# AdaLN block: chunked decayed delta-rule attention followed by a gated MLP

A Trainium2 kernel in raw Bass, and a series of changes to it. Each change is traced through the code, then its result is given.

A setup block builds decay powers and modulation rows, and begins streaming the weights through four staging buffers `wst`; ScalarE writes each slot's `w_hi` copy and VectorE's `differs` records whether it differs from the original. The main block then runs `STEPS` = 32 attention steps over 128-token tiles, alternating between two groups of two batches. Every compute engine walks one shared list, `mixed`, which interleaves the attention chain of the current step with MLP layer items of an earlier one; the first step has no MLP, so its layer items convert remaining weight slots instead. The chain inverts a triangular matrix by levels, with `turn`, `mi` and `upd` passing `inv`, `inv_t`, `mi` and the two `lv` buffers between VectorE, TensorE, ScalarE and GpSimd. Counting semaphores, most of them raised once per step or per layer item, order this work.

## The inputs

The reference program's inputs, by name, type and shape:

~~~text
L0_attn_out: float32 [4, 2048, 256]
L0_attn_Ww: float32 [256, 256]
L0_attn_Wr: float32 [256, 256]
L0_attn_decay: float32 [4]
L0_attn_log_alpha: float32 [4]
L0_ffn_w1_w: float32 [1024, 256]
L0_ffn_w1_s: float32 [1024]
L0_ffn_w2_w: float32 [1024, 256]
L0_ffn_w2_s: float32 [1024]
L0_ffn_h1_w: float32 [1024, 1024]
L0_ffn_h1_s: float32 [1024]
L0_ffn_h2_w: float32 [1024, 1024]
L0_ffn_h2_s: float32 [1024]
L0_ffn_w3_w: float32 [256, 1024]
L0_ffn_w3_s: float32 [256]
L0_c: float32 [4, 256]
L0_wmod: float32 [256, 1536]
~~~

## The kernel

This version passes the check below. Parts that the changes do not touch are left out, as marked.

~~~python
from contextlib import ExitStack
import numpy as np
import concourse.bass as bass
from concourse import mybir
F32 = mybir.dt.float32
F32R = mybir.dt.float32r
I32 = mybir.dt.int32
ACT = mybir.ActivationFunctionType
ALU = mybir.AluOpType
AX = mybir.AxisListType
P = 128
B, T, D = 4, 2048, 256
H, DH, C = 4, 64, 64
HID = 1024
KT = D // P
HK = HID // P
NB = 2
NG = B // NB
NP = NB * (H // 2)
STEPS = (T // P) * NG
TOK = NB * P
LEVELS = 6
HB = C // 2
EPS = 1e-5
# ... lines 25 to 28 left out
BLOCKS = BLK_W3 + HK * KT
SLOT = 8
SLOTS = BLOCKS // SLOT
STAGES = 4
EARLY = 2 * STAGES
CO_ID, CO_EYE = 0, P
CO_MASK = CO_EYE + HB
CO_UP = CO_MASK + LEVELS * C
CO_DIST = CO_UP + C
CO_TURN = CO_DIST + 1
CO_ROW = CO_TURN + P
CO_BLK = CO_ROW + P
CO_E = CO_BLK + 2
CO_N = CO_E + 1
# ... lines 43 to 62 left out
def selectors():
    return np.repeat(np.eye(B, dtype=np.float32), P, axis=1)
def half(k):
    return slice(C * k, C * k + C)
def adaln_block(nc, x, wts, wv, wr, wmod, cT, scales, s3, decay, const, sel, out):
    pow_dram = nc.dram_tensor("decay_powers", (H, P), F32, kind="Internal").ap()
    with ExitStack() as ctx:
        def sb(name, shape, dt=F32, c=ctx):
            return c.enter_context(nc.sbuf_tensor(name, [P] + list(shape), dt))
        def sem(name):
            return ctx.enter_context(nc.semaphore(name))
        def sems(name, n):
            return [sem(f"{name}{i}") for i in range(n)]
        duo = [ctx.enter_context(nc.psum_tensor(f"duo{i}", [P, 2, 512], F32)) for i in range(2)]
        solo = [ctx.enter_context(nc.psum_tensor(f"solo{i}", [P, 512], F32)) for i in range(2)]
        mlp = [ctx.enter_context(nc.psum_tensor(f"mlp{i}", [P, 512], F32)) for i in range(2)]
# ... lines 79 to 114 left out
        def load_slot(sp, u):
            if u >= STAGES:
                sp.wait_ge(diff_done, u - STAGES + 1)
            sp.dma_start(wst[u % STAGES][:], wts[u]).then_inc(wst_in[u % STAGES], 16)
        def high_part(act, u):
            act.wait_ge(wst_in[u % STAGES], 16 * (u // STAGES + 1))
            act.copy(w_hi[:, SLOT * u:SLOT * (u + 1), :], wst[u % STAGES][:].rearrange("p (b n) -> p b n", n=P)).then_inc(hi_done, 1)
        def differs(dve, u):
            dve.wait_ge(hi_done, u + 1)
            if u > 0:
                dve.wait_ge(diff_done, u)
            dve.scalar_tensor_tensor(diff[:], wst[u % STAGES][:], 1.0,
                                     w_hi[:, SLOT * u:SLOT * (u + 1), :].bitcast(F32).rearrange("p b n -> p (b n)"),
                                     ALU.mult, ALU.not_equal, accum_out=slot_diff[:, u:u + 1]).then_inc(diff_done, 1)
        with ExitStack() as tmp:
# ... lines 130 to 137 left out
            NPAIR = H // 2
# ... lines 139 to 144 left out
            DEC_PAIR, DEC_ALL, DEC_ALPHA = slice(0, NPAIR), slice(NPAIR, NPAIR + H), slice(NPAIR + H, NPAIR + H + NPAIR)
            with nc.Block() as block:
                @block.sync
                def _(sp):
                    sp.dma_start(dec[:], decay).then_inc(decay_in, 16)
                    sp.dma_start(con[:], const).then_inc(const_in, 16)
                    sp.dma_start(xin[:], x[0:NB, 0:P, :].rearrange("b p d -> p b d")).then_inc(x_in, 16)
                    sp.dma_start(wst[0][:], wts[0]).then_inc(wst_in[0], 16)
                    sp.wait_ge(pow_row, 1)
                    sp.dma_start(pow_dram, pow_row_sb[0:H, :]).then_inc(pow_out, 16)
                    sp.dma_start(wst[1][:], wts[1]).then_inc(wst_in[1], 16)
                    sp.wait_ge(pow_out, 16)
                    for c in range(2):
                        shifted = bass.AP(pow_dram.tensor, pow_dram.offset, [[1, C], [P, H], [1, C]])
                        sp.dma_start(hank[half(c)], shifted).then_inc(pow_in, 16)
                    for s in range(2, STAGES):
                        sp.dma_start(wst[s][:], wts[s]).then_inc(wst_in[s], 16)
                    for u in range(STAGES, EARLY + STAGES):
                        load_slot(sp, u)
                @block.scalar
                def _(act):
                    for dst, src in ((cT_sb[:], cT), (wmod_sb[:], wmod)):
                        act.dma_start(dst, src).then_inc(c_in, 16)
                    for dst, src in ((s3_sb[0:B], s3), (sel_sb[0:B], sel.rearrange("b (a p) -> b a p", p=P)), (scale_sb[:], scales),
                                     (wv_sb[:], wv), (wr_sb[:], wr)):
                        act.dma_start(dst, src).then_inc(small_in, 16)
                    act.wait_ge(c_in, 2 * 16)
                    act.activation(scT[:], cT_sb[:], ACT.Silu).then_inc(silu_done, 1)
                    for u in range(EARLY // 2):
                        high_part(act, u)
                    for b in range(B):
                        act.wait_ge(mod_spread, b + 1)
                        act.copy(mods[:, b, 0:2, :], duo[b % 2][:, 0, :].rearrange("p (k d) -> p k d", k=2)).then_inc(spread[0], 1)
                        high_part(act, EARLY // 2 + b)
                @block.gpsimd
                def _(pool):
                    pool.wait_ge(decay_in, 16)
                    pool.wait_ge(const_in, 16)
                    pool.tensor_scalar(edec[:, 0:NPAIR + H], dec[:, 0:NPAIR + H], -1.0, None, ALU.mult).then_inc(pool_done, 1)
                    pool.tensor_copy(edec[:, DEC_ALPHA], dec[:, DEC_ALPHA]).then_inc(pool_done, 1)
                    pool.memset(chunk_decay[:], float(C)).then_inc(pool_done, 1)
                    pool.wait_ge(pool_done, 3)
                    pool.tensor_tensor(gam[:], con[:, CO_E:CO_E + 1].to_broadcast([P, 2 * NPAIR + H]), edec[:], ALU.pow).then_inc(exp_ready, 1)
                    pool.wait_ge(gamma_ready, 1)
                    pool.tensor_tensor(powers[:], gam[:, DEC_ALL], con[:, CO_DIST:CO_DIST + 1].to_broadcast([P, H]), ALU.pow).then_inc(pow_ready, 1)
                    pool.tensor_tensor(chunk_decay[:], gam[:, DEC_PAIR], chunk_decay[:], ALU.pow)
                    pool.memset(minus_half[:], -0.5)
                    for g in range(NG):
                        pool.memset(state[g][:], 0.0)
                        pool.memset(rT[g][:], 0.0)
                        pool.memset(last[g][0:1], 0.0)
                @block.vector
                def _(dve):
                    dve.wait_ge(exp_ready, 1)
                    dve.tensor_scalar(gam[:, 0:NPAIR + H], gam[:, 0:NPAIR + H], 1.0, None, ALU.add).then_inc(gamma_mid, 1)
                    dve.wait_ge(gamma_mid, 1)
                    dve.reciprocal(gam[:, 0:NPAIR + H], gam[:, 0:NPAIR + H]).then_inc(gamma_ready, 1)
                    dve.wait_ge(pow_turned, 1)
                    dve.tensor_copy(pow_row_sb[0:H, :], solo[1][0:H, 0:P]).then_inc(pow_row, 1)
                    def tables():
                        dve.wait_ge(pow_full, 2)
                        near_pow = solo[0][:, 0:H * C].rearrange("p (k n) -> p k n", n=C)
                        for k in range(LEVELS):
                            m = con[:, CO_MASK + k * C:CO_MASK + (k + 1) * C]
                            dve.tensor_tensor(level_mask[:, k].rearrange("p e q n -> p (e q) n"), near_pow, m.unsqueeze(1).to_broadcast([P, H, C]), ALU.mult)
                        up = con[:, CO_UP:CO_UP + C].unsqueeze(1).to_broadcast([P, NPAIR, C])
                        for e in range(2):
                            for b in range(NB):
                                dve.tensor_tensor(intra_mask[:, e, b], near_pow[:, e * NPAIR:(e + 1) * NPAIR, :], up, ALU.mult)
                            dve.tensor_copy(tail_decay[:].rearrange("p (q e) -> p e q", e=2)[:, e, :], near_pow[:, e * NPAIR:(e + 1) * NPAIR, C - 1])
                            for c in range(2):
                                row_pow = solo[1][half(e), e * NPAIR * C:(e + 1) * NPAIR * C].rearrange("p (q n) -> p q n", n=C)
                                dve.tensor_copy(head_decay[half(e), :, c, :], row_pow)
                    def modulation():
                        lo_bank, mid_bank, hi_bank = duo[0][0:B, 0, :], duo[0][0:B, 1, :], duo[1][0:B, 0, :]
                        dve.wait_ge(mod_full, 1)
                        dve.tensor_copy(row[0:B, 0, :], lo_bank[:, 0:D])
                        dve.tensor_scalar(row[0:B, 1, :], lo_bank[:, D:2 * D], 1.0, None, ALU.add)
                        dve.tensor_copy(row[0:B, 2, :], mid_bank[:, 0:D])
                        dve.tensor_copy(row[0:B, 3, :], hi_bank[:, D:2 * D]).then_inc(row_done, 1)
                        g = row[0:B, 2:4, :]
                        dve.wait_ge(row_done, 1)
                        dve.tensor_scalar(sgn[0:B], g, 0.0, 2.0, ALU.is_ge, ALU.mult)
                        dve.scalar_tensor_tensor(mag[0:B], g, -1.0, g, ALU.mult, ALU.max).then_inc(gate_done, 1)
                        dve.wait_ge(gate_done, 1)
                        dve.tensor_scalar(sgn[0:B], sgn[0:B], -1.0, None, ALU.add)
                        dve.tensor_scalar(mag[0:B], mag[0:B], 0.25, None, ALU.max).then_inc(gate_done, 1)
                        dve.wait_ge(gate_done, 2)
                        dve.tensor_tensor(g, mag[0:B], sgn[0:B], ALU.mult).then_inc(gate_done, 1)
                        dve.wait_ge(gate_done, 3)
                        dve.wait_ge(small_in, 5 * 16)
                        dve.tensor_tensor(row[0:B, 3, :], row[0:B, 3, :], s3_sb[0:B, :], ALU.mult).then_inc(gate_done, 1)
                        dve.wait_ge(col_full, 1)
                        for k in range(KT):
                            dve.tensor_copy(sbm[:, k, :], mlp[0][:, B * k:B * k + B])
                            dve.tensor_scalar(cb1[:, k, :], mlp[0][:, B * (KT + k):B * (KT + k + 1)], 1.0, None, ALU.add)
                    for u in range(2):
                        differs(dve, u)
                    modulation()
                    for u in range(2, EARLY // 2):
                        differs(dve, u)
                    tables()
                    for b in range(B):
                        dve.wait_ge(mod_spread, b + 1)
                        dve.tensor_copy(mods[:, b, 2:4, :], duo[b % 2][:, 1, :].rearrange("p (k d) -> p k d", k=2)).then_inc(spread[1], 1)
                        differs(dve, EARLY // 2 + b)
                    for h in range(NPAIR):
                        dve.tensor_scalar(wr_sb[:, h, :], wr_sb[:, h, :], gam[:, NPAIR + H + h:NPAIR + H + h + 1], None, ALU.mult)
                @block.tensor
                def _(pe):
                    pe.wait_ge(pow_ready, 1)
                    pe.transpose(solo[1][0:H, 0:P], powers[:], con[:, CO_ID:CO_ID + P]).then_inc(pow_turned, 1)
                    pe.wait_ge(silu_done, 1)
                    for i, bank in enumerate((duo[0][0:B, 0, :], duo[0][0:B, 1, :], duo[1][0:B, 0, :])):
                        for k in range(KT):
                            mm = pe.matmul(bank, scT[:, k, :], wmod_sb[:, k, 2 * D * i:2 * D * (i + 1)], start=k == 0, stop=k == KT - 1)
                    mm.then_inc(mod_full, 1)
                    for q in range(2 * KT):
                        for k in range(KT):
                            mm = pe.matmul(mlp[0][:, B * q:B * q + B], wmod_sb[:, k, 3 * D + q * P:3 * D + (q + 1) * P],
                                           scT[:, k, :], start=k == 0, stop=k == KT - 1)
                    mm.then_inc(col_full, 1)
                    pe.wait_ge(pow_in, 32)
                    flat = hank[:].rearrange("p h n -> p (h n)")
                    pe.matmul(solo[0][:, 0:H * C], con[:, CO_TURN:CO_TURN + P], flat, start=True, stop=True).then_inc(pow_full, 1)
                    pe.matmul(solo[1][:, 0:H * C], con[:, CO_ROW:CO_ROW + P], flat, start=True, stop=True).then_inc(pow_full, 1)
                    pe.wait_ge(gate_done, 4)
                    for b in range(B):
                        if b >= 2:
                            for i in range(2):
                                pe.wait_ge(spread[i], b - 1)
                        for i in range(2):
                            mm = pe.matmul(duo[b % 2][:, i, :], sel_sb[0:B, b, :], row[0:B, 2 * i:2 * i + 2, :].rearrange("p k d -> p (k d)"),
                                           start=True, stop=True)
                        mm.then_inc(mod_spread, 1)
        main(nc, ctx, sb, sem, sems, locals())
def main(nc, ctx, sb, sem, sems, env):
# ... lines 282 to 286 left out
    x_in, const_in, diff_done, flag_col, flag_row, flag_max, flag_set, load_slot, high_part, differs = (env[k] for k in (
        "x_in", "const_in", "diff_done", "flag_col", "flag_row", "flag_max", "flag_set", "load_slot", "high_part", "differs"))
    ident = con[:, CO_ID:CO_ID + P]
    st1 = sb("st1", [NB, 6])
    mv1 = sb("mv1", [NB, 2])
# ... lines 292 to 307 left out
    near = lv[0][:].rearrange("p e q n -> p (e q) n")
    inv = sb("inv", [2 * NP, HB])
    inv_t = sb("inv_t", [2 * NP, HB])
    invT = sb("invT", [2, NP, C])
    mi = sb("mi", [2 * NP, HB])
    vn = sb("vn", [NP, 2, DH])
    o_state = sb("o_state", [NP, P])
    oT = sb("oT", [NP, P])
    x1 = [sb(f"x1_{i}", [NB, D]) for i in range(2)]
    st2 = sb("st2", [NB, 6])
    mv2 = sb("mv2", [NB, 2])
    ve2 = sb("ve2", [NB])
    rstd2 = sb("rstd2", [NB])
    xn2 = sb("xn2", [NB, D])
    h2 = sb("h2", [KT, NB, P])
    xh = sb("xh", [KT, TOK], F32R)
    xl = sb("xl", [KT, TOK], F32R)
    gate = [sb(f"gate{i}", [TOK]) for i in range(2)]
    full = [sb(f"full{i}", [TOK]) for i in range(2)]
    y = sb("y", [NB, D])
    unused = sb("unused", [1])
    w_full = sb("w_full", [SLOT, P])
    ln1_stats, ln1_mv, ln1_ve, ln1_rstd = sem("ln1_stats"), sem("ln1_mv"), sem("ln1_ve"), sem("ln1_rstd")
    h_mid, h_ready, sq_ready, ss_ready = sem("h_mid"), sem("h_ready"), sem("sq_ready"), sem("ss_ready")
    ss_floor, rinv_ready, r_ready, gah_ready, base_ready = (sem(k) for k in (
        "ss_floor", "rinv_ready", "r_ready", "gah_ready", "base_ready"))
    hT_full, hT_ready, rT_full, rT_carry, rT_ready = (sem(k) for k in ("hT_full", "hT_ready", "rT_full", "rT_carry", "rT_ready"))
    v_full, v_ready, kg_ready = sem("v_full"), sem("v_ready"), sem("kg_ready")
    keys_in, last_in = sem("keys_in"), sem("last_in")
    gram_full, intra_ready, rg_ready = sem("gram_full"), sem("intra_ready"), sem("rg_ready")
    near_ready, gram_ready, silu_loaded = sems("near_ready", 2), sems("gram_ready", 2), sem("silu_loaded")
    inv_sum, inv_ready, inv_t_ready, invT_ready = sem("inv_sum"), sems("inv_ready", LEVELS), sems("inv_t_ready", LEVELS), sem("invT_ready")
    diag_ready = sem("diag_ready")
    lv_ready, mi_full, mi_ready, upd_full = (sems(k, LEVELS) for k in ("lv_ready", "mi_full", "mi_ready", "upd_full"))
    pred_full, u_ready, vn_full, vn_ready, ds_full, state_ready = (sems(k, 2) for k in (
        "pred_full", "u_ready", "vn_full", "vn_ready", "ds_full", "state_ready"))
    o_state_ready, oT_ready, ao_full, ao_scaled, x1_ready = sem("o_state_ready"), sem("oT_ready"), sem("ao_full"), sem("ao_scaled"), sem("x1_ready")
    ln2_stats, ln2_mv, ln2_ve, ln2_rstd, xn2_ready = (sem(k) for k in (
        "ln2_stats", "ln2_mv", "ln2_ve", "ln2_rstd", "xn2_ready"))
    h2T_full, h2_ready, xh_ready, xl_ready = sem("h2T_full"), sem("h2_ready"), sem("xh_ready"), sem("xl_ready")
    l_full, l_act, l_ready = sems("l_full", 3), sems("l_act", 3), sems("l_ready", 3)
    prod_ready, l1_hi = sem("prod_ready"), sem("l1_hi")
    y_full, y_mid, y_ready = sems("y_full", NB), sems("y_mid", NB), sem("y_ready")
    y_out = sem("y_out")
    w_in = sem("w_in")
    y_half = sems("y_half", NB)
    layers = [(name, m) for name in ("l1", "l2", "l3") for m in range(HK)]
    chain = [(name, k) for k in range(1, LEVELS) for name in ("mi", "upd")]
    chain += [(name, c) for c in range(2) for name in ("pred", "new", "state")] + [("attn_out", 0)]
    mixed = [("start", 0), ("y", 0), ("ln2", 0), ("y", 1), ("values", 0), ("gram", 0), ("keys", 0)]
    FILL = {("mi", 1): 3, ("upd", 1): 1, ("mi", 2): 2, ("upd", 2): 2, ("pred", 0): 0}
    next_layer = iter(layers)
    for k, item in enumerate(chain):
        fill = FILL.get(item, 1)
        mixed += [next(next_layer) for _ in range(fill)] + [item]
    mixed += list(next_layer) + [("norm2", 0)]
    def put_after(item, *new):
        at = mixed.index(item) + 1
        mixed[at:at] = new
    put_after(("l1", 1), ("turn", 0))
    put_after(("upd", 2), ("intra", 0))
    for k in range(1, LEVELS - 1):
        put_after(("upd", k), ("turn", k))
    next_norm = {("turn", 2): "stats", ("turn", 3): "norm", ("turn", 4): "unit"}
    slot_at = {layers[(len(layers) - 4) * i // (SLOTS - EARLY)]: EARLY + i for i in range(SLOTS - EARLY)}
    def walk(part, now_on, pre=None, split=None):
        has_att, has_mlp, has_y, has_next = now_on
        for name, k in mixed:
            if name == "y":
                if has_y:
                    part(name, k)
            elif name in ("l1", "l2", "l3", "ln2"):
                if has_mlp:
                    part(name, k)
                elif has_att and split and (name, k) in slot_at:
                    split(slot_at[name, k])
            elif has_att:
                part(name, k)
            if has_next and pre and (name, k) in next_norm:
                pre(next_norm[name, k])
    ALL = (True, True, True, True)
    def first_step(step):
        step(0, 0, 0, (True, False, False, True))
    def run(eng, step):
        step(1, 1, 0, (True, True, False, True))
        step(2, 0, 1, ALL)
        with eng.Fori(2, STEPS // 2) as i:
            step(2 * i - 1, 1, i - 1, ALL)
            step(2 * i, 0, i, ALL)
        step(STEPS - 1, 1, STEPS // 2 - 1, (True, True, True, False))
        step(STEPS, 0, STEPS // 2, (False, True, True, False))
        step(STEPS + 1, 1, STEPS // 2, (False, False, True, False))
    def after(eng, semaphore, value):
        if not isinstance(value, int) or value > 0:
            eng.wait_ge(semaphore, value)
    def tokens(dram, g, t):
        rows = slice(t * P, (t + 1) * P) if isinstance(t, int) else bass.ds(t * P, P)
        return dram[g * NB:(g + 1) * NB, rows, :].rearrange("b p d -> p b d")
    def pairs(ap):
        return ap.rearrange("p (q n) -> p q n", q=NP)
    def grams(e):
        return duo[1][:, e, 0:NP * (C + 1)].rearrange("p (q n) -> p q n", n=C + 1)
    def nth(n, k):
        return HK * n - (HK - 1 - k)
    blocks = [(q, c, e) for q in range(NP) for c, e in ((0, 0), (1, 1), (0, 1), (1, 0))]
    quarters = [(e, q, c, i) for e in range(2) for q in range(NP) for c in range(2) for i in range(2)]
    def quarter(c, i):
        return slice(C * c + HB * i, C * c + HB * i + HB)
    def of_head(ap):
        return ap.rearrange("p (k n) -> p k n", n=HB)
    pair_of = [(b, hp) for b in range(NB) for hp in range(H // 2)]
    UNITS = 3 * HK + 2 * NB
    unit = {key: u for u, key in enumerate(layers)} | {("y", b): 3 * HK + 2 * b for b in range(NB)}
    def units_done(m, u):
        return UNITS * m - (UNITS - 1 - u)
    with nc.Block() as block:
        @block.sync
        def _(sp):
            def load(parts):
                for dst, blk, count in parts:
                    sp.dma_start(w_full[:, dst:dst + count, :],
                                 wts[blk // SLOT].rearrange("p (b n) -> p b n", n=P)[:, blk % SLOT:blk % SLOT + count, :]).then_inc(w_in, 32 // len(parts))
            def load_layers(m):
                for k in range(HK):
                    if k == 0:
                        after(sp, y_full[NB - 1], m - 1)
                    else:
                        sp.wait_ge(l_full[0], nth(m, k - 1))
                    load([(KT * i, w + KT * k, KT) for i, w in enumerate((BLK_W1, BLK_W2))])
# ... lines 437 to 443 left out
            def load_last(m):
                for k in range(NB):
                    if k == 0:
                        sp.wait_ge(l_full[2], nth(m, HK - 1))
                    else:
                        sp.wait_ge(y_full[k - 1], m)
                    load([(0, BLK_W3, SLOT)])
                    sp.wait_ge(y_half[k], m)
                    load([(0, BLK_W3 + SLOT, SLOT)])
            def program(general):
                run(sp, lambda *args: step(general, *args))
            kg_rows = kg[:].rearrange("p (b q) e d -> p b (q e d)", b=NB)
            def keys(g):
                sp.dma_start(kg_rows[1:P], r[0:P - 1]).then_inc(keys_in, 16)
                sp.dma_start(kg_rows[0:1], last[g][0:1]).then_inc(keys_in, 16)
            def last_token(n, g):
                sp.wait_ge(kg_ready, n + 1)
                sp.dma_start(last[g][0:1], r[P - 1:P]).then_inc(last_in, 16)
            def step(general, n, g, t, now_on):
                has_att, has_mlp, has_y, has_next = now_on
# ... lines 464 to 492 left out
        def _(pool):
            def rsqrt(dst, src, done):
                pool.tensor_tensor(dst[:], src[:], minus_half[:, 0:src.shape[1]], ALU.pow).then_inc(done, 1)
            def pre(name, nxt):
                if name == "stats":
                    pool.wait_ge(ln1_ve, nxt)
                    rsqrt(rstd1, ve1, ln1_rstd)
                if name == "norm":
                    pool.wait_ge(ss_floor, nxt)
                    rsqrt(rinv, ssm, rinv_ready)
            def residual(g, nxt, now):
                pool.wait_ge(h_ready, nxt)
                pool.tensor_tensor(gah[:], h[:], ga[:, g * NB:(g + 1) * NB, :], ALU.mult).then_inc(gah_ready, 1)
                pool.wait_ge(gah_ready, nxt)
                if now is not None:
                    pool.wait_ge(x1_ready, now)
                pool.tensor_tensor(base[:], xin[:], gah[:], ALU.add).then_inc(base_ready, 1)
            def step(n, g, t, now_on):
                now, has_next = n + 1, now_on[3]
                def part(name, k):
                    if name == "start":
                        pool.wait_ge(rT_ready, now)
                        pool.tensor_tensor(rg[:].rearrange("p (b q) n -> p b q n", b=NB),
                                           rT[g][:, :, 1:P + 1].rearrange("p (b q) n -> p b q n", b=NB),
                                           head_decay[:].rearrange("p q c n -> p q (c n)").unsqueeze(1).to_broadcast([P, NB, H // 2, P]),
                                           ALU.mult).then_inc(rg_ready, 1)
                    if name == "gram" or (name == "mi" and k < LEVELS - 1):
                        level = k + 1
                        if level == 2:
                            pool.wait_ge(inv_sum, now)
                        if level >= 3:
                            pool.wait_ge(mi_full[level - 2], now)
                        for e in range(2):
                            if level == 1:
                                pool.wait_ge(gram_ready[e], now)
                            ins = pool.tensor_tensor(lv[level % 2][:, e].rearrange("p (b q) n -> p b (q n)", b=NB),
                                                     gram[:, e].rearrange("p (b q) n -> p b (q n)", b=NB),
                                                     level_mask[:, level, e].rearrange("p q n -> p (q n)").unsqueeze(1).to_broadcast([P, NB, P]), ALU.mult)
                        ins.then_inc(lv_ready[level], 1)
                    if name == "attn_out":
                        pool.wait_ge(ln2_ve, now)
                        rsqrt(rstd2, ve2, ln2_rstd)
                        if has_next:
                            residual(1 - g, n + 2, now)
                walk(part, now_on, lambda name: pre(name, n + 2))
            pre("stats", 1)
            pre("norm", 1)
            residual(0, 1, None)
            first_step(step)
            run(pool, step)
        @block.scalar
        def _(act):
            def step(n, g, t, now_on):
                now = n + 1
                def part(name, k):
                    if name == "start":
                        act.wait_ge(hT_full, now)
                        act.copy(hT[:].rearrange("p k b n -> p (k b n)"), duo[0][:, 0, :]).then_inc(hT_ready, 1)
                    if name == "values":
                        act.wait_ge(v_full, now)
                        act.copy(v[:].rearrange("p b n -> p (b n)"), solo[0][:]).then_inc(v_ready, 1)
                    if name == "gram":
                        act.wait_ge(gram_full, now)
                        for e in range(2):
                            if e == 1:
                                act.wait_ge(near_ready[0], now)
                            act.copy(gram[:, e], grams(e)[:, :, 0:C]).then_inc(gram_ready[e], 1)
                    if name == "mi":
                        act.wait_ge(mi_full[k], now)
                        act.copy(mi[:].rearrange("p k n -> p (k n)"), duo[0][:, 0, 0:2 * NP * HB]).then_inc(mi_ready[k], 1)
                    if name == "upd" and k == LEVELS - 1:
                        act.wait_ge(inv_t_ready[k - 1], now)
                        for i in range(2):
                            ins = act.activation(invT[:].rearrange("p e q n -> p (e q) n")[:, :, HB * i:HB * (i + 1)], inv_t[:],
                                                 ACT.Identity, scale=con[:, CO_BLK + i:CO_BLK + i + 1])
                        ins.then_inc(diag_ready, 1)
                        act.wait_ge(diag_ready, now)
                        act.wait_ge(upd_full[k], now)
                        for c in range(2):
                            ins = act.activation(invT[quarter(c, 0)].rearrange("p e q n -> p (e q) n")[:, :, HB:C],
                                                 of_head(duo[0][quarter(c, 0), 1, 0:2 * NP * HB]), ACT.Copy, scale=-1.0)
                        ins.then_inc(invT_ready, 1)
                    if name == "new":
                        act.wait_ge(vn_full[k], now)
                        act.copy(vn[half(k)].rearrange("p q e n -> p (q e n)"), solo[1][half(k), :]).then_inc(vn_ready[k], 1)
                    if name == "state" and k == 1:
                        act.wait_ge(ds_full[1], now)
                        act.copy(o_state[:].rearrange("p q n -> p (q n)"), duo[0][:, 1, :]).then_inc(o_state_ready, 1)
                    if name == "ln2":
                        act.wait_ge(h2T_full, n)
                        for kt in range(KT):
                            for b in range(NB):
                                ins = act.activation(h2[:, kt, b, :], solo[1][:, (kt * NB + b) * P:(kt * NB + b + 1) * P], ACT.Identity,
                                                     bias=sbm[:, kt, (1 - g) * NB + b:(1 - g) * NB + b + 1],
                                                     scale=cb1[:, kt, (1 - g) * NB + b:(1 - g) * NB + b + 1])
                        ins.then_inc(h2_ready, 1)
                    if name == "norm2":
                        after(act, silu_loaded, n)
                        act.activation(unused[:], con[:, CO_E:CO_E + 1], ACT.Silu).then_inc(silu_loaded, 1)
                    if name == "l1":
                        act.wait_ge(l_full[0], nth(n, k))
                        if k >= 2:
                            act.wait_ge(prod_ready, nth(n, k - 2))
                        act.activation(gate[k % 2][:], mlp[k % 2][:, 0:TOK], ACT.Silu,
                                       scale=scale_sb[:, 0, k:k + 1]).then_inc(l_act[0], 1)
                        for j in ([k - 1] if k > 0 else []) + ([k] if k == HK - 1 else []):
                            act.wait_ge(prod_ready, nth(n, j))
                            act.copy(act_hi[0][:, j, :], full[j % 2][:]).then_inc(l1_hi, 1)
                    if name in ("l2", "l3"):
                        layer = 1 if name == "l2" else 2
                        act.wait_ge(l_full[layer], nth(n, k))
                        if k >= 2:
                            act.wait_ge(l_ready[layer], nth(n, k - 2))
                        else:
                            act.wait_ge(l_ready[layer - 1], nth(n, HK - 2 + k))
                        s = scale_sb[:, layer + 1, k:k + 1]
                        act.activation(full[k % 2][:], mlp[k % 2][:, 0:TOK], ACT.Gelu, scale=s)
                        act.activation(act_hi[layer % 2][:, k, :], mlp[k % 2][:, 0:TOK], ACT.Gelu, scale=s).then_inc(l_act[layer], 1)
                walk(part, now_on, split=lambda slot: high_part(act, slot))
            first_step(step)
            run(act, step)
        @block.vector
        def _(dve):
            def norm_stats(src, st, mv, ve, count, stats_done, mv_done, ve_done):
                for b in range(NB):
                    ins = dve.bn_stats(st[:, b, :], src[:, b, :])
                ins.then_inc(stats_done, 1)
                dve.wait_ge(const_in, 16)
                dve.wait_ge(stats_done, count)
                for b in range(NB):
                    ins = dve.bn_aggr(mv[:, b, :], st[:, b, :])
                ins.then_inc(mv_done, 1)
                dve.wait_ge(mv_done, count)
                dve.tensor_scalar(ve[:], mv[:, :, 1], EPS, None, ALU.add).then_inc(ve_done, 1)
            def pre(name, g, nxt):
# ... lines 628 to 630 left out
                if name == "norm":
                    dve.wait_ge(ln1_rstd, nxt)
                    after(dve, base_ready, nxt - 1)
                    for b in range(NB):
                        ins = dve.scalar_tensor_tensor(h[:, b, :], xin[:, b, :], mv1[:, b, 0:1], ca1[:, g * NB + b, :], ALU.subtract, ALU.mult)
                    ins.then_inc(h_mid, 1)
                    dve.wait_ge(h_mid, nxt)
                    for b in range(NB):
                        ins = dve.scalar_tensor_tensor(h[:, b, :], h[:, b, :], rstd1[:, b:b + 1], sa[:, g * NB + b, :], ALU.mult, ALU.add)
                    ins.then_inc(h_ready, 1)
                    dve.wait_ge(h_ready, nxt)
                    after(dve, last_in, 16 * (nxt - 1))
# ... lines 643 to 651 left out
            def step(n, g, t, now_on):
                now = n + 1
                def low_part(layer, k):
                    dve.tensor_tensor(act_lo[layer % 2][:, k, :], full[k % 2][:], act_hi[layer % 2][:, k, :].bitcast(F32),
                                      ALU.subtract).then_inc(l_ready[layer], 1)
                def part(name, k):
# ... lines 658 to 667 left out
                    if name == "gram":
# ... lines 669 to 675 left out
                        dve.wait_ge(near_ready[1], now)
                        dve.tensor_tensor(inv[:], near[:, :, 0:HB], near[:, :, HB:C], ALU.add).then_inc(inv_sum, 1)
                        dve.wait_ge(inv_sum, now)
                        dve.tensor_tensor(inv[:], inv[:], con[:, CO_EYE:CO_EYE + HB].unsqueeze(1).to_broadcast([P, 2 * NP, HB]), ALU.add).then_inc(inv_ready[0], 1)
                    if name == "upd" and k < LEVELS - 1:
                        dve.wait_ge(upd_full[k], now)
                        dve.tensor_tensor(inv[:], inv[:], of_head(duo[0][:, 1, 0:2 * NP * HB]), ALU.subtract).then_inc(inv_ready[k], 1)
                    if name == "turn":
                        dve.wait_ge(inv_ready[k], now)
                        dve.transpose(inv_t[:].rearrange("p k n -> p (k n)"), inv[:].rearrange("p k n -> p (k n)")).then_inc(inv_t_ready[k], 1)
                    if name == "intra":
                        dve.wait_ge(gram_ready[1], now)
                        for e in range(2):
                            ins = dve.tensor_tensor(intra[:, e], grams(e)[:, :, 1:C + 1], intra_mask[:, e].rearrange("p b q n -> p (b q) n"), ALU.mult)
                        ins.then_inc(intra_ready, 1)
                    if name == "pred":
                        if k == 0:
# ... lines 693 to 696 left out
                    if name == "state":
# ... lines 698 to 700 left out
                        for q in range(H // 2):
                            ins = dve.scalar_tensor_tensor(s[:, q], s[:, q], chunk_decay[:, q:q + 1], ds[:, q], ALU.mult, ALU.add)
                        ins.then_inc(state_ready[k], 1)
                        if k == 1:
                            dve.wait_ge(o_state_ready, now)
# ... lines 706 to 717 left out
                    if name == "norm2":
                        dve.wait_ge(ln2_rstd, now)
                        for b in range(NB):
                            ins = dve.tensor_scalar(xn2[:, b, :], x1[g][:, b, :], mv2[:, b, 0:1], rstd2[:, b:b + 1], ALU.subtract, ALU.mult)
                        ins.then_inc(xn2_ready, 1)
                    if name == "ln2":
                        dve.wait_ge(h2_ready, n)
# ... lines 725 to 741 left out
                    if name == "y":
# ... lines 743 to 749 left out
                        if k == NB - 1:
                            ins.then_inc(y_ready, 1)
                walk(part, now_on, lambda name: pre(name, 1 - g, n + 2), lambda slot: differs(dve, slot))
            for name in ("stats", "norm", "unit"):
                pre(name, 0, 1)
            first_step(step)
            dve.wait_ge(diff_done, SLOTS)
            dve.tensor_reduce(any_diff[:], slot_diff[:], AX.X, ALU.max).then_inc(flag_col, 1)
            dve.wait_ge(flag_row, 1)
# ... lines 759 to 763 left out
        def _(pe):
            def program(general):
                run(pe, lambda *args: step(general, *args))
            def step(general, n, g, t, now_on):
                now = n + 1
                def weights_in(m, u):
                    pe.wait_ge(w_in, 32 * units_done(m, u))
                def product(dst, w, parts, is_first, is_last):
                    for i, part in enumerate(parts):
                        general_ops = (w[1], part.bitcast(F32)) if general else (w[0], part)
                        mm = pe.matmul(dst, *general_ops, start=is_first and i == 0, stop=is_last and i == 1)
                    return mm
                def layer(name, k):
# ... lines 777 to 792 left out
                    if name in ("l2", "l3"):
# ... lines 794 to 796 left out
                        if k < 2:
                            pe.wait_ge(prod_ready if i == 1 else l_act[i - 1], nth(n, HK - 2 + k))
                        if k >= 2:
                            pe.wait_ge(l_act[i], nth(n, k - 2))
# ... lines 801 to 827 left out
                def part(name, k):
# ... lines 829 to 855 left out
                    if name == "mi":
                        pe.wait_ge(const_in, 16)
                        pe.wait_ge(lv_ready[k], now)
                        pe.wait_ge(inv_ready[k - 1] if k < LEVELS - 1 else inv_t_ready[k - 1], now)
                        for e, q, c, i in quarters:
                            if k < LEVELS - 1:
# ... lines 862 to 868 left out
                    if name == "upd":
                        pe.wait_ge(const_in, 16)
                        if k < LEVELS - 1:
                            pe.wait_ge(inv_t_ready[k - 1], now)
                        pe.wait_ge(mi_ready[k], now)
                        left = inv_t if k < LEVELS - 1 else inv
# ... lines 875 to 939 left out
INPUTS = ("x", "wts", "wv", "wr", "wmod", "cT", "scales", "s3", "decay", "const", "sel")
def kernel(**inputs):
# ... lines 942 to 944 left out
    def turned(w):
        o, i = w.shape
        return w.reshape(o // P, P, i // P, P).transpose(3, 0, 2, 1).reshape(P, -1, P)
# ... lines 948 to 967 left out
    aps = [nc.dram_tensor(f"in_{k}", arrays[k].shape, F32, kind="ExternalInput").ap() for k in INPUTS]
    out = nc.dram_tensor("out_y", (B, T, D), F32, kind="ExternalOutput").ap()
# ... lines 970 to 973 left out
~~~

## The check

Each version is built for the chip and then run in the instruction-level simulator with its race detector on. The run must end, and the outputs must be finite and agree with the reference within bounds. A version can fail by a data race (a PSUM bank conflict among them), a semaphore race, a deadlock, NaN or inf, wrong values, a read of memory that it has not written, or a refusal by the build. The simulator fills memory that was never written with NaN and refuses most reads of bytes that still belong to an earlier tile.

## Change 1, to the kernel above

~~~diff
--- before.py
+++ after.py
@@ -337,7 +337,6 @@
     gram_full, intra_ready, rg_ready = sem("gram_full"), sem("intra_ready"), sem("rg_ready")
     near_ready, gram_ready, silu_loaded = sems("near_ready", 2), sems("gram_ready", 2), sem("silu_loaded")
     inv_sum, inv_ready, inv_t_ready, invT_ready = sem("inv_sum"), sems("inv_ready", LEVELS), sems("inv_t_ready", LEVELS), sem("invT_ready")
-    diag_ready = sem("diag_ready")
     lv_ready, mi_full, mi_ready, upd_full = (sems(k, LEVELS) for k in ("lv_ready", "mi_full", "mi_ready", "upd_full"))
     pred_full, u_ready, vn_full, vn_ready, ds_full, state_ready = (sems(k, 2) for k in (
         "pred_full", "u_ready", "vn_full", "vn_ready", "ds_full", "state_ready"))
@@ -355,10 +354,9 @@
     chain = [(name, k) for k in range(1, LEVELS) for name in ("mi", "upd")]
     chain += [(name, c) for c in range(2) for name in ("pred", "new", "state")] + [("attn_out", 0)]
     mixed = [("start", 0), ("y", 0), ("ln2", 0), ("y", 1), ("values", 0), ("gram", 0), ("keys", 0)]
-    FILL = {("mi", 1): 3, ("upd", 1): 1, ("mi", 2): 2, ("upd", 2): 2, ("pred", 0): 0}
     next_layer = iter(layers)
     for k, item in enumerate(chain):
-        fill = FILL.get(item, 1)
+        fill = 2 if k < HK // 2 else 0 if item == ("pred", 0) else 1
         mixed += [next(next_layer) for _ in range(fill)] + [item]
     mixed += list(next_layer) + [("norm2", 0)]
     def put_after(item, *new):
@@ -560,13 +558,12 @@
                     if name == "mi":
                         act.wait_ge(mi_full[k], now)
                         act.copy(mi[:].rearrange("p k n -> p (k n)"), duo[0][:, 0, 0:2 * NP * HB]).then_inc(mi_ready[k], 1)
+                    if name == "turn" and k == LEVELS - 2:
+                        act.wait_ge(inv_t_ready[k], now)
+                        for i in range(2):
+                            act.activation(invT[:].rearrange("p e q n -> p (e q) n")[:, :, HB * i:HB * (i + 1)], inv_t[:],
+                                           ACT.Identity, scale=con[:, CO_BLK + i:CO_BLK + i + 1])
                     if name == "upd" and k == LEVELS - 1:
-                        act.wait_ge(inv_t_ready[k - 1], now)
-                        for i in range(2):
-                            ins = act.activation(invT[:].rearrange("p e q n -> p (e q) n")[:, :, HB * i:HB * (i + 1)], inv_t[:],
-                                                 ACT.Identity, scale=con[:, CO_BLK + i:CO_BLK + i + 1])
-                        ins.then_inc(diag_ready, 1)
-                        act.wait_ge(diag_ready, now)
                         act.wait_ge(upd_full[k], now)
                         for c in range(2):
                             ins = act.activation(invT[quarter(c, 0)].rearrange("p e q n -> p (e q) n")[:, :, HB:C],
~~~

This rebalances how many layer items precede the early chain items, moves the two `Identity` activations that fill `invT` to the last `turn`, and removes `diag_ready`. Two things are to be checked: whether those `invT` writes are complete before the `ACT.Copy` activations overwrite part of them, and whether every wait in the new `mixed` order is met by work that can already run.

The `i` = 1 `Identity` writes columns `HB:C` of `invT` on all 128 partitions; the `ACT.Copy` pair rewrites those columns on partitions 0-31 and 64-95. ScalarE issues both `Identity` activations at `turn` 4, directly behind `upd` 4, hence ahead of its `act.copy` at `mi` 5. That copy raises `mi_ready[5]`, PE's `upd` 5 waits for it, and ScalarE waits `upd_full[5]` before the `ACT.Copy` pair. The Trainium skill makes ScalarE's queue strict FIFO with increments fired on completion, so this round trip covers the writes and `diag_ready` is redundant.

`HK // 2` is 4, so 2, 4, 6 and 8 layer items now precede `mi` 1, `upd` 1, `mi` 2 and `upd` 2, against 3, 4, 6 and 8. Only `mi` 1 and `("l1", 2)` swap. PE's `mi` 1 waits `lv_ready[1]` and `inv_ready[0]`, both raised at `gram`; ScalarE's `l1` 2 waits `l_full[0]` and `prod_ready`. Neither needs the other. ScalarE's wait at `turn` 4 needs the VectorE transpose of that item, which follows `upd_full[4]`, so it is reachable.

Verdict: it passes the check.

Result: the version passed the check.

## Change 2, to the kernel above

~~~diff
--- before.py
+++ after.py
@@ -355,10 +355,9 @@
     chain = [(name, k) for k in range(1, LEVELS) for name in ("mi", "upd")]
     chain += [(name, c) for c in range(2) for name in ("pred", "new", "state")] + [("attn_out", 0)]
     mixed = [("start", 0), ("y", 0), ("ln2", 0), ("y", 1), ("values", 0), ("gram", 0), ("keys", 0)]
-    FILL = {("mi", 1): 3, ("upd", 1): 1, ("mi", 2): 2, ("upd", 2): 2, ("pred", 0): 0}
     next_layer = iter(layers)
     for k, item in enumerate(chain):
-        fill = FILL.get(item, 1)
+        fill = 2 if k < HK // 2 else 0 if item == ("pred", 0) else 1
         mixed += [next(next_layer) for _ in range(fill)] + [item]
     mixed += list(next_layer) + [("norm2", 0)]
     def put_after(item, *new):
~~~

This replaces the `FILL` table with a rule that puts two layer items before each of the first four chain items, leaving the later counts as they were. Two things are to be checked: whether every wait around `turn`, `mi` and `upd` is met by work its producer can reach in the new `mixed` order, and whether `inv_t`, `mi` and `lv` keep each value until its last reader finishes.

Running totals of layer items before `mi` 1, `upd` 1, `mi` 2 and `upd` 2 go from 3, 4, 6, 8 to 2, 4, 6, 8, so only `mi` 1 and `("l1", 2)` trade places. PE's `mi` 1 waits `lv_ready[1]` and `inv_ready[0]`, raised at `gram`; GpSimd's `mi` 1 waits `inv_sum`, also from `gram`. PE's `upd` 1 waits `inv_t_ready[0]` from `turn` 0 and `mi_ready[1]` from `mi` 1. Each producer stands earlier in `mixed`. ScalarE's `l1` 2 waits only `l_full[0]` and `prod_ready`.

`turn` k waits `inv_ready[k]`, which for k >= 1 VectorE raises after `upd_full[k]`, so `upd` k has finished with `inv_t`. PE's `mi` k + 1 starts behind that same signal (`inv_t_ready[4]` for the last), so `mi` is rewritten only after `upd` k read it. From level 3 on, GpSimd writes `lv[level % 2]` after `mi_full[level - 2]`, the buffer's previous reader; level 2 waits `inv_sum`, the read of `near`. Across steps, VectorE waits `o_state_ready`, which ScalarE raises behind its `Identity` reads of `inv_t`.

Verdict: it passes the check.

Result: the version passed the check.

## Change 3, on top of change 1

~~~diff
--- before.py
+++ after.py
@@ -337,6 +337,7 @@
     gram_full, intra_ready, rg_ready = sem("gram_full"), sem("intra_ready"), sem("rg_ready")
     near_ready, gram_ready, silu_loaded = sems("near_ready", 2), sems("gram_ready", 2), sem("silu_loaded")
     inv_sum, inv_ready, inv_t_ready, invT_ready = sem("inv_sum"), sems("inv_ready", LEVELS), sems("inv_t_ready", LEVELS), sem("invT_ready")
+    diag_ready = sem("diag_ready")
     lv_ready, mi_full, mi_ready, upd_full = (sems(k, LEVELS) for k in ("lv_ready", "mi_full", "mi_ready", "upd_full"))
     pred_full, u_ready, vn_full, vn_ready, ds_full, state_ready = (sems(k, 2) for k in (
         "pred_full", "u_ready", "vn_full", "vn_ready", "ds_full", "state_ready"))
@@ -354,9 +355,10 @@
     chain = [(name, k) for k in range(1, LEVELS) for name in ("mi", "upd")]
     chain += [(name, c) for c in range(2) for name in ("pred", "new", "state")] + [("attn_out", 0)]
     mixed = [("start", 0), ("y", 0), ("ln2", 0), ("y", 1), ("values", 0), ("gram", 0), ("keys", 0)]
+    FILL = {("mi", 1): 3, ("upd", 1): 2, ("mi", 2): 2, ("upd", 2): 1, ("pred", 0): 0}
     next_layer = iter(layers)
     for k, item in enumerate(chain):
-        fill = 2 if k < HK // 2 else 0 if item == ("pred", 0) else 1
+        fill = FILL.get(item, 1)
         mixed += [next(next_layer) for _ in range(fill)] + [item]
     mixed += list(next_layer) + [("norm2", 0)]
     def put_after(item, *new):
@@ -558,12 +560,11 @@
                     if name == "mi":
                         act.wait_ge(mi_full[k], now)
                         act.copy(mi[:].rearrange("p k n -> p (k n)"), duo[0][:, 0, 0:2 * NP * HB]).then_inc(mi_ready[k], 1)
-                    if name == "turn" and k == LEVELS - 2:
-                        act.wait_ge(inv_t_ready[k], now)
+                    if name == "upd" and k == LEVELS - 1:
+                        act.wait_ge(inv_t_ready[k - 1], now)
                         for i in range(2):
                             act.activation(invT[:].rearrange("p e q n -> p (e q) n")[:, :, HB * i:HB * (i + 1)], inv_t[:],
                                            ACT.Identity, scale=con[:, CO_BLK + i:CO_BLK + i + 1])
-                    if name == "upd" and k == LEVELS - 1:
                         act.wait_ge(upd_full[k], now)
                         for c in range(2):
                             ins = act.activation(invT[quarter(c, 0)].rearrange("p e q n -> p (e q) n")[:, :, HB:C],
~~~

This restores a `FILL` table with slightly different counts, declares `diag_ready` again, and moves the `Identity` activations on `invT` back into the last `upd`, directly before the wait on `upd_full[k]`. Two things are to be checked: whether every wait in the new `mixed` order is met by work that can run, and whether the `Identity` writes to `invT` are complete before the `ACT.Copy` activations overwrite part of them.

`FILL` puts 3, 2, 2 and 1 layer items before `mi` 1, `upd` 1, `mi` 2 and `upd` 2. PE's `upd` k below level 5 waits `inv_t_ready[k - 1]` and `mi_ready[k]`, raised at `turn` k - 1 and `mi` k; `mi` k waits `lv_ready[k]` and `inv_ready[k - 1]` (`inv_t_ready[4]` at level 5), raised a round earlier or at `gram`. All of these stand ahead in `mixed`, so these waits can be met.

The `i` = 1 `Identity` writes columns `HB:C` of `invT` on all 128 partitions. The first `ACT.Copy` writes the same columns on `quarter(0, 0)`, partitions 0-31. Between them stands only `act.wait_ge(upd_full[k], now)`. PE's `upd` 5 skips the `inv_t_ready` wait and takes `mi_ready[5]`, raised by ScalarE's copy at `mi` 5, which is issued before the `Identity` pair.

So `upd_full[5]` covers ScalarE only through that copy and can already be raised when the pair is issued. Neither `Identity` carries a `then_inc`. The Trainium skill says back-to-back ACTIVATEs overlap, so queue order does not complete the first write, and the two writes to `invT` race.

Verdict: it fails with a data race.

Result: the version failed with a data race.

~~~text
RaceCondition: Single-core race (core 0)
WRITE(invT) without proper synchronization with prior op WRITE(invT) which is Activation instruction #41, but this WRITE is only synchronized with Activation instructions through #39.
Prior Instruction I-1124 : ACT Activation out=[dt.float32@invT_set+32:[[512, 128], [64, 8], [1, 32]]] in=[dt.float32@inv_t_set:[[256, 128], [1, 256]], 0, dt.float32@con_set+866:[[868, 128], [1, 1]], 0] func=ActivationFunctionType.Identity 
Current Instruction I-1126 : ACT Activation wait:S[upd_full5]>=1 out=[dt.float32@invT_set+32:[[512, 32], [64, 8], [1, 32]]] in=[dt.float32@duo0_set+512:[[1024, 32], [1, 256]], 0, -1, 0] func=ActivationFunctionType.Copy 
~~~

## Change 4, to the kernel above

~~~diff
--- before.py
+++ after.py
@@ -170,12 +170,13 @@
                         act.dma_start(dst, src).then_inc(small_in, 16)
                     act.wait_ge(c_in, 2 * 16)
                     act.activation(scT[:], cT_sb[:], ACT.Silu).then_inc(silu_done, 1)
-                    for u in range(EARLY // 2):
+                    for u in range(STAGES):
                         high_part(act, u)
                     for b in range(B):
                         act.wait_ge(mod_spread, b + 1)
                         act.copy(mods[:, b, 0:2, :], duo[b % 2][:, 0, :].rearrange("p (k d) -> p k d", k=2)).then_inc(spread[0], 1)
-                        high_part(act, EARLY // 2 + b)
+                        for u in range(STAGES + 2 * b, STAGES + 2 * b + 2):
+                            high_part(act, u)
                 @block.gpsimd
                 def _(pool):
                     pool.wait_ge(decay_in, 16)
@@ -192,7 +193,6 @@
                     for g in range(NG):
                         pool.memset(state[g][:], 0.0)
                         pool.memset(rT[g][:], 0.0)
-                        pool.memset(last[g][0:1], 0.0)
                 @block.vector
                 def _(dve):
                     dve.wait_ge(exp_ready, 1)
~~~

This has the scalar engine's setup loop call `high_part` on two slots per batch instead of one, and removes the gpsimd memset of `last[g][0:1]`. Two things are to be checked: whether `hi_done` and the contents of `wst` still match the slot that each `high_part` and `differs` call handles, and whether `last[g][0:1]` is written before `keys` first reads it for each group.

`STAGES` is 4, so ScalarE's setup now runs `high_part` on slots 0-3 and then on 4-11, while VectorE's setup still runs `differs` on 0-7. `hi_done` reaches 12. In the first step `split` starts again at `EARLY` = 8, so slots 8-11 are converted twice. `differs(8)` needs `hi_done` 9, already passed, and may read `w_hi` while ScalarE rewrites it; `differs(12)` needs 13, which the repeated slot 8 supplies. The count no longer names the slot.

That fault begins at layer items, and `("keys", 0)` stands before `("l1", 0)` in `mixed`, so the other place can be met first. `keys(g)` issues `sp.dma_start(kg_rows[0:1], last[g][0:1])`. The removed `pool.memset(last[g][0:1], 0.0)` filled that row in setup. The other writer is `last_token`, which waits `kg_ready` at n + 1, the signal for the `kg` that `keys` itself fills. In step 0, with `g` = 0, the read of `last[0]` therefore precedes its first write, and the DMA reads memory that the kernel never wrote.

Verdict: it reads memory that it has not written, or goes out of bounds.

Result: the version read memory that it had not written, or went out of bounds.

~~~text
RuntimeError: Attempt to read data for sbuf tensor last0 (id: 26) accessed memory that's uninitialized
~~~
